# A change to a kernel

A Trainium2 kernel in Tile for eight cores. Each change is traced through the code before it is run; then its result is given, and at the end why.

## The inputs

From the reference program:

~~~python
kernel_name = 'mk_sandwich_d1_jaxref_r8_7ac624'
~~~

The reference program's inputs, by name, type and shape, before any split over the cores:

~~~text
L0_attn_hidden_states: bfloat16 [4, 256, 512]
L0_attn_Wq: bfloat16 [4096, 512]
L0_attn_Wk_down: bfloat16 [256, 512]
L0_attn_Wv_down: bfloat16 [256, 512]
L0_attn_Wk_up: bfloat16 [1024, 256]
L0_attn_Wv_up: bfloat16 [1024, 256]
L0_attn_Wo: bfloat16 [512, 4096]
L0_ffn_gate_w: bfloat16 [16, 512]
L0_ffn_w_gate_up: bfloat16 [16, 256, 512]
L0_ffn_w_down: bfloat16 [16, 512, 128]
L0_ffn_shared_w_gate_up: bfloat16 [1024, 512]
L0_ffn_shared_w_down: bfloat16 [512, 512]
~~~

## The kernel

This version passes the check below.

~~~python
from contextlib import ExitStack
from concourse import mybir
import concourse.bass as bass
from concourse.masks import make_identity
from concourse.libnrt import PhysicalAddress, get_dma_mask_from_physical, logical_to_physical_core_id
BF = mybir.dt.bfloat16
F32 = mybir.dt.float32
ALU = mybir.AluOpType
ACTF = mybir.ActivationFunctionType
AX = mybir.AxisListType
PLAN = """
Qm00 Km0 Qe00/a Qm01 Ke0/v S010 Qe01/a Vm1 R010/v S000 E010/a Qm10 Ve1/v R000/v E000/a Qm11 Qe10/v S011 Km1
R011/v Qe11/a Vm0 E011/a Ke1/v S100 S111 R100/v Qm20 Ve0/a E100/a C01/v C00/v N011/v N010/p Qm21 R111/v N000/p
Qm31 Qe20/a Qe21/v E111/a C10/v N100/p T011 Qe31/v S200 T000 Qm30 X011/v X000/a R200/v E200/a S311 Qe30/v O00
T100 T010 Y00/v S300 X010/a C20/v R300/v W00 N200/p E300/a X100/v O01 R311/v T200 O10 Y01/v E311/a S310 S210
C30/v R310/v W01 N300/p X200/a R210/v E310/a O20 T300 Y10/v S110 E210/a S211 X300/v W10 C31/v R110/v N311/p
Y20/a R211/v O30 E110/a W20 N310/p Y30/v E211/a C11/v W30 N111/v N110/v C21/v N210/v T111 send0/a xch0 T310
N211/v T110 X310/a X111/v T311 X110/v T211 X311/v T210 X211/a O11 X210/v O31 z0/v Y11/a O21 L10/v Y31/a W11
Y21/a L20/v p10/p W21 m10/p L30/v x10/v p20/p W31 m20/p hn00/v hn01/v hf00 send1/a xch1 hf01 he00/v he01/v za1
fix0/p lg0 U00 g10/v th0/a tab/a z1 U04 g20/v L11/v sl00/a Bm00 sl04/a U01 L21/v p11/p Be00/a A04/v m11/p
M00/p U02 L31/v sl01/a x11/v p21/p m21/p A00/v sl02/a Dz04 hn10/v hn11/a Bm01 M01/v hf10 fix1/p hf11 A01/v
Be01/a U03 he11/v he10/v M02/v A02/v lg1 U14 sl03/a g11/v th1/a pick/p U11 sl14/a M03/v g21/v A03/v Bm10 A14/v
sl11/a U13 Be10/v M11/v U10 A11/v sl13/a Bm11 sl10/a U12 Be11/a M10/v A10/v M13/v Dz14 sl12/a A13/v Dp0 M12/v
A12/v Dp3 Dp2 Dp1 send2/a Do2 xch2 Do0 Do1 Do3 z2
"""
EPS = 1e-5
SCALE = 1.0 / (128.0 ** 0.5)
ALL8 = [list(range(8))]
def input_shard_spec():
    return {
        "L0_attn_hidden_states": (("core_a", "core_b"), None, None),
        "L0_attn_Wq": ("hbm", None),
        "L0_attn_Wk_up": ("hbm", None),
        "L0_attn_Wv_up": ("hbm", None),
        "L0_attn_Wo": (None, "hbm"),
        "L0_ffn_w_gate_up": ("hbm", None, None),
        "L0_ffn_w_down": ("hbm", None, None),
        "L0_ffn_shared_w_down": (None, "hbm"),
    }
def phys_of(arm, rank):
    return logical_to_physical_core_id(arm.logical - arm.logical % 8 + rank, arm.node_id_4)
def n_engines(arm, src, dst):
    return bin(get_dma_mask_from_physical(phys_of(arm, src) % 128, phys_of(arm, dst))).count("1")
def route(arm, dst_rank):
    phys = phys_of(arm, dst_rank)
    pa = PhysicalAddress.from_phys(phys, node_id=arm.node_id_4)
    return dict(pid=pa.pnc, routing_id=pa.rid, dma_engine_mask=get_dma_mask_from_physical(int(arm) % 128, phys))
def kernel(tc, ins, outs):
    nc = tc.nc
    x = ins["L0_attn_hidden_states"]
    wq, wkd, wvd = ins["L0_attn_Wq"], ins["L0_attn_Wk_down"], ins["L0_attn_Wv_down"]
    wku, wvu, wo = ins["L0_attn_Wk_up"], ins["L0_attn_Wv_up"], ins["L0_attn_Wo"]
    gw, wgu, wdn = ins["L0_ffn_gate_w"], ins["L0_ffn_w_gate_up"], ins["L0_ffn_w_down"]
    sgu, sdn = ins["L0_ffn_shared_w_gate_up"], ins["L0_ffn_shared_w_down"]
    out = outs[0]
    with tc.sbuf_pool(name="const", bufs=1) as cp, tc.sbuf_pool(name="wts", bufs=1) as wp, \
            tc.sbuf_pool(name="act", bufs=1) as ap, tc.sbuf_pool(name="work", bufs=3) as kp, ExitStack() as stack:
        x_sb = [ap.tile([128, 512], BF, name=f"x_sb{c}") for c in range(2)]
        nc.sync.dma_start(out=x_sb[0][:], in_=x[0, 0:128, :])
        nc.sync.dma_start(out=x_sb[1][:], in_=x[0, 128:256, :])
        gw_nat = wp.tile([16, 512], BF, name="gw_nat")
        nc.gpsimd.dma_start(out=gw_nat[:], in_=gw[:, :])
        own = nc.sync.partition_id() % 2
        wkdT = wp.tile([128, 4, 256], BF, name="wkdT")
        wvdT = wp.tile([128, 4, 256], BF, name="wvdT")
        nc.sync.dma_start_transpose(out=wkdT[:], in_=wkd[:, :])
        nc.sync.dma_start_transpose(out=wvdT[:], in_=wvd[:, :])
        wkuT = wp.tile([128, 2, 512], BF, name="wkuT")
        wvuT = wp.tile([128, 2, 512], BF, name="wvuT")
        wq01 = [wp.tile([128, 4, 512], BF, name=f"wqT{g}") for g in range(2)]
        wq23 = wp.tile([128, 4, 1024], BF, name="wqT23")
        wo_2 = [wp.tile([128, 8, 512], BF, name=f"woT{g}") for g in range(2)]
        wqT = [wq01[0][:], wq01[1][:], wq23[:, :, 0:512], wq23[:, :, 512:1024]]
        woT = [wo_2[g // 2][:, (g % 2) * 4:(g % 2) * 4 + 4, :] for g in range(4)]
        nc.sync.dma_start_transpose(out=wq01[0][:], in_=wq[0:512, :])
        nc.sync.dma_start_transpose(out=wkuT[:], in_=wku[:, :])
        nc.sync.dma_start_transpose(out=wvuT[:], in_=wvu[:, :])
        nc.sync.dma_start_transpose(out=wq01[1][:], in_=wq[512:1024, :])
        nc.sync.dma_start_transpose(out=wq23[:], in_=wq[1024:2048, :])
        for g in range(2):
            nc.sync.dma_start_transpose(out=wo_2[g][:], in_=wo[:, g * 1024:(g + 1) * 1024])
        gwT = wp.tile([128, 4, 16], BF, name="gwT")
        sguT = wp.tile([128, 4, 512], BF, name="sguT")
        sdnT = wp.tile([128, 2, 512], BF, name="sdnT")
        wgu_f = wgu.rearrange("e i h -> (e i) h")
        wdn_f = wdn.rearrange("e h i -> (e h) i")
        wguT = [wp.tile([128, 4, n], BF, name=f"wguT{n}") for n in (1536, 512)]
        wdnT = [wp.tile([128, 1, 2048], BF, name=f"wdnT{n}") for n in range(2)]
        def load_gu(n):
            nc.sync.dma_start_transpose(out=wguT[n][:], in_=wgu_f[n * 1536:1536 + n * 512, :])
        def load_dn(n):
            nc.sync.dma_start_transpose(out=wdnT[n][:], in_=wdn_f[n * 2048:(n + 1) * 2048, :])
        def load_gs(n):
            nc.sync.dma_start_transpose(out=sguT[:, :, n * 256:(n + 1) * 256], in_=sgu[bass.ds(own * 256 + n * 512, 256), :])
        def load_sdn():
            nc.sync.dma_start_transpose(out=sdnT[:], in_=sdn[:, :])
        load_gu(0)
        ident = cp.tile([128, 128], BF, name="ident")
        make_identity(nc, ident[:])
        mask = cp.tile([128, 256], F32, name="mask")
        nc.gpsimd.memset(mask[:], 0.0)
        nc.gpsimd.affine_select(out=mask[:, 128:256], in_=mask[:, 128:256], compare_op=ALU.is_ge, fill=-1e9,
                                base=0, pattern=[[-1, 128]], channel_multiplier=1)
        iota16 = cp.tile([128, 16], F32, name="iota16")
        nc.gpsimd.iota(out=iota16[:], pattern=[[1, 16]], base=0, channel_multiplier=0,
                       allow_small_or_imprecise_dtypes=True)
        mhalf = cp.tile([128, 1], F32, name="mhalf")
        nc.gpsimd.memset(mhalf[:], -0.5)
        gid = nc.gpsimd.partition_id() % 2
        nc.gpsimd.remote_dma_hostgen_rebase()
        gath = [ap.tile([128, 8, 256], BF, name=f"gath{c}") for c in range(2)]
        for c in range(2):
            nc.gpsimd.memset(gath[c][:], 0.0)
        epsb = cp.tile([128, 1], F32, name="epsb")
        nc.vector.memset(epsb[:], EPS)
        zeros = cp.tile([128, 512], BF, name="zeros")
        nc.vector.memset(zeros[:], 0.0)
        scr = cp.tile([128, 3], F32, name="scr")
        rank = cp.tile([128, 2], BF, name="rank")
        nc.scalar.activation(out=scr[:, 2:3], in_=epsb[:], func=ACTF.Sqrt)
        vid = nc.vector.partition_id() % 2
        teid = nc.tensor.partition_id() % 2
        nc.vector.tensor_copy(out=rank[:, 0:1], in_=zeros[:, bass.ds(vid, 1)])
        ET = mybir.EngineType
        order = {ET.PE, ET.DVE, ET.Activation, ET.Pool}
        pp = stack.enter_context(tc.psum_pool(name="ps", bufs=1))
        ms = ExitStack()
        ms.enter_context(tc.manual_schedule(engines=order))
        def pair(name):
            return pp.tile([128, 2, 512], F32, name=name, tag="y")
        y2b = pair("y")
        y = [y2b[:, c, :] for c in range(2)]
        def wide(name, dt=F32):
            return pp.tile([128, 512], dt, name=name, tag="mm", bufs=4)
        def warm(n):
            wps = wide("wps")
            for _ in range(n):
                nc.tensor.matmul(wps[:], lhsT=zeros[:, 0:128], rhs=zeros[:], start=True, stop=True)
        warm(5)
        fill = wide("fill")
        nc.tensor.matmul(fill[:, 0:128], lhsT=zeros[:, 0:128], rhs=zeros[:, bass.ds(teid, 128)], start=True, stop=True)
        warm(3)
        st = kp.tile([128, 2, 6], F32, name="x_st")
        mv = kp.tile([128, 2, 2], F32, name="x_mv")
        sd = [kp.tile([128, 1], F32, name="x_sd", bufs=2) for c in range(2)]
        rs = [kp.tile([128, 1], F32, name="x_rs", bufs=2) for c in range(2)]
        xn = [kp.tile([128, 512], BF, name="xn", bufs=2) for c in range(2)]
        xT = ap.tile([128, 4, 256], BF, name="xT")
        def x_stats(c):
            nc.vector.bn_aggr(out=mv[:, c, :], in_=st[:, c, :])
            nc.scalar.activation(out=sd[c][:], in_=mv[:, c, 1:2], func=ACTF.Sqrt, bias=epsb[:])
        def x_norm(c):
            if c:
                nc.vector.reciprocal(out=rs[c][:], in_=sd[c][:])
            nc.vector.tensor_scalar(out=xn[c][:], in0=x_sb[c][:], scalar1=mv[:, c, 0:1], scalar2=rs[c][:],
                                    op0=ALU.subtract, op1=ALU.mult)
        def x_flip(c):
            tp = pp.tile([128, 4, 128], BF, name="tp", tag="mm", bufs=4)
            for k in range(4):
                nc.tensor.transpose(tp[:, k, :], xn[c][:, k * 128:(k + 1) * 128], ident[:])
            eng = nc.vector.tensor_copy if c else nc.scalar.copy
            eng(out=xT[:, :, c * 128:(c + 1) * 128], in_=tp[:])
        nc.vector.bn_stats(out=st[:, 0, :], in_=x_sb[0][:])
        x_stats(0)
        nc.vector.bn_stats(out=st[:, 1, :], in_=x_sb[1][:])
        nc.vector.reciprocal(out=rs[0][:], in_=sd[0][:])
        x_stats(1)
        x_norm(0)
        gwp = pp.tile([128, 4, 16], BF, name="gwp", tag="s", bufs=2)
        for k in range(4):
            nc.tensor.transpose(gwp[:, k, :], gw_nat[:, k * 128:(k + 1) * 128], ident[0:16, 0:16])
        x_flip(0)
        x_norm(1)
        x_flip(1)
        warm(2)
        nc.vector.tensor_copy(out=gwT[:], in_=gwp[:])
        nc.scalar.activation(out=scr[:, 0:1], in_=epsb[:], func=ACTF.Exp)
        mxs = ap.tile([128, 2], F32, name="mxs")
        vxe = ap.tile([128, 2], F32, name="vxe")
        xc = [ap.tile([128, 512], F32, name=f"xc{c}") for c in range(2)]
        nc.gpsimd.tensor_copy(out=mxs[:], in_=mv[:, :, 0])
        nc.gpsimd.tensor_scalar(out=vxe[:], in0=mv[:, :, 1], scalar1=EPS, scalar2=None, op0=ALU.add)
        for c in range(2):
            nc.gpsimd.tensor_scalar(out=xc[c][:], in0=x_sb[c][:], scalar1=mxs[:, c:c + 1], scalar2=None, op0=ALU.subtract)
        iota8 = cp.tile([128, 8], F32, name="iota8")
        nc.gpsimd.tensor_copy(out=iota8[:], in_=iota16[:, bass.ds(gid * 8, 8)])
        cmpT = ap.tile([128, 4, 8, 32], BF, name="cmpT")
        xTv = xT[:].rearrange("p k (m jh jp) -> p k jp jh m", jh=4, jp=2)
        for half in range(2):
            lat = pp.tile([128, 4, 4, 32], F32, name="lat", tag="mm", bufs=4)
            for hq in range(4):
                hk = half * 4 + hq
                for k in range(4):
                    for q in range(4):
                        jp, w = q // 2, q % 2
                        wd = wvdT if w else wkdT
                        nc.tensor.matmul(lat[q * 32:(q + 1) * 32, :, hq, :],
                                         lhsT=wd[:, k, hk * 32:(hk + 1) * 32],
                                         rhs=xTv[:, k, jp], start=(k == 0), stop=(k == 3),
                                         tile_position=(0, q * 32))
            eng = nc.scalar.copy if half else nc.vector.tensor_copy
            eng(out=cmpT[:, :, half * 4:half * 4 + 4, :], in_=lat[:])
        kT = ap.tile([128, 4, 256], BF, name="kT")
        v_sb = ap.tile([128, 2, 512], BF, name="v_sb")
        got = [ap.tile([128, 512], BF, name=f"got{c}") for c in range(3)]
        y_sb = [ap.tile([128, 512], BF, name=f"y_sb{c}") for c in range(3)]
        x1 = ap.tile([128, 2, 512], F32, name="x1")
        x1o = ap.tile([128, 512], F32, name="x1o")
        zx = ap.tile([128, 512], F32, name="zx")
        hn = [[ap.tile([128, 256], BF, name=f"hn{c}{h}") for h in range(2)] for c in range(2)]
        hT = [[ap.tile([128, 2, 128], BF, name=f"hT{c}{h}") for h in range(2)] for c in range(2)]
        mixB = [ap.tile([128, 8, 128], BF, name=f"mixB{c}") for c in range(2)]
        aT = [ap.tile([128, 2, 2, 128], BF, name=f"aT{q}") for q in range(5)]
        t = {}
        n_down = [0, 0]
        n_act = [0]
        def small(name, n=1, dt=F32):
            return kp.tile([128, n], dt, name=name, bufs=2)
        def move(e, out, in_):
            return (nc.scalar.copy if e == "a" else nc.vector.tensor_copy)(out=out, in_=in_)
        def ps(tag, shape, dt=F32):
            return pp.tile(shape, dt, name="ps_" + tag, tag=tag, bufs=4 if tag == "mm" else 2)
        def Km(e, hp):
            p = t["K", hp] = ps("mm", [128, 2, 256])
            for i in range(2):
                h = hp * 2 + i
                for c in range(2):
                    nc.tensor.matmul(p[:, i, :], lhsT=wkuT[:, c, h * 128:(h + 1) * 128],
                                     rhs=cmpT[:, c].rearrange("p a b -> p (a b)"), start=(c == 0), stop=(c == 1))
        def Ke(e, hp):
            move(e, kT[:, hp * 2:hp * 2 + 2, :], t["K", hp][:])
        def Vm(e, s):
            p = t["V", s] = ps("mm", [128, 512])
            for c in range(2):
                nc.tensor.matmul(p[:], lhsT=cmpT[:, 2 + c, s * 4:s * 4 + 4, :].rearrange("p a b -> p (a b)"),
                                 rhs=wvuT[:, c, :], start=(c == 0), stop=(c == 1))
        def Ve(e, s):
            move(e, v_sb[:, s, :], t["V", s][:])
        def Qm(e, g, hp):
            if ("q", g) not in t:
                t["q", g] = kp.tile([128, 2, 4, 128], BF, name="qT", bufs=4)
            p = t["Q", g, hp] = ps("mm", [128, 2, 256])
            for i in range(2):
                h = hp * 2 + i
                for k in range(4):
                    nc.tensor.matmul(p[:, i, :], lhsT=wqT[g][:, k, h * 128:(h + 1) * 128], rhs=xT[:, k, :],
                                     start=(k == 0), stop=(k == 3))
        def Qe(e, g, hp):
            move(e, t["q", g][:, :, hp * 2:hp * 2 + 2, :].rearrange("p c i t -> p i c t"),
                 t["Q", g, hp][:].rearrange("p i (c t) -> p i c t", c=2))
        def S(e, g, c, b):
            n, per = 128 * (c + 1), 4 // (c + 1)
            if ("P", g, c) not in t:
                t["P", g, c] = kp.tile([128, 4, n], BF, name="P", tag=f"P{c}", bufs=4)
                t["sum", g, c] = kp.tile([128, 4], F32, name="sums", tag="sums", bufs=8)
                t["max", g, c] = kp.tile([128, 4], F32, name="nmax", tag="nmax", bufs=8)
            p = t["S", g, c, b] = ps("s", [128, per, n])
            for i in range(per):
                nc.tensor.matmul(p[:, i, :], lhsT=t["q", g][:, c, b * per + i, :], rhs=kT[:, g, 0:n], start=True, stop=True)
        def R(e, g, c, b):
            n, per = 128 * (c + 1), 4 // (c + 1)
            sm = t["sm", g, c, b] = kp.tile([128, per, n], F32, name="sm", tag="sm", bufs=6)
            for i in range(per):
                h = b * per + i
                nc.vector.tensor_tensor_reduce(out=sm[:, i, :], in0=t["S", g, c, b][:, i, :], in1=mask[:, 256 - n:256],
                                               scale=-SCALE, scalar=3.0e38, op0=ALU.add, op1=ALU.min,
                                               accum_out=t["max", g, c][:, h:h + 1])
        def E(e, g, c, b):
            per = 4 // (c + 1)
            for i in range(per):
                h = b * per + i
                nc.scalar.activation(out=t["P", g, c][:, h, :], in_=t["sm", g, c, b][:, i, :], func=ACTF.Exp, scale=-1.0,
                                     bias=t["max", g, c][:, h:h + 1], accum_out=t["sum", g, c][:, h:h + 1])
        def C(e, g, c):
            rec = t["rec", g, c] = kp.tile([128, 4], F32, name="rec", tag="rec", bufs=8)
            nc.vector.reciprocal(out=rec[:], in_=t["sum", g, c][:])
        def N(e, g, c, b):
            n, per = 128 * (c + 1), 4 // (c + 1)
            p, rec = t["P", g, c], t["rec", g, c]
            if e == "p":
                hs = slice(b * per, (b + 1) * per)
                r_b = rec[:, hs].rearrange("p (h o) -> p h o", o=1).broadcast_to([128, per, n])
                nc.gpsimd.tensor_tensor(out=p[:, hs, :], in0=p[:, hs, :], in1=r_b, op=ALU.mult)
                return
            for h in range(b * per, (b + 1) * per):
                nc.vector.tensor_scalar(out=p[:, h, :], in0=p[:, h, :], scalar1=rec[:, h:h + 1], scalar2=None, op0=ALU.mult)
        def T(e, g, c, s):
            p = t["T", g, c, s] = ps("mm", [128, 4, 128], BF)
            for h in range(4):
                nc.tensor.transpose(p[:, h, :], t["P", g, c][:, h, s * 128:(s + 1) * 128], ident[:])
        def X(e, g, c, s):
            o = t["PT", g, c, s] = kp.tile([128, 512], BF, name="PT", tag="PT", bufs=6)
            move(e, o[:], t["T", g, c, s][:].rearrange("p h t -> p (h t)"))
        def O(e, g, c):
            p = t["O", g, c] = ps("mm", [128, 512])
            for s in range(c + 1):
                nc.tensor.matmul(p[:], lhsT=v_sb[:, s, g * 128:(g + 1) * 128], rhs=t["PT", g, c, s][:],
                                 start=(s == 0), stop=(s == c))
        def Y(e, g, c):
            o = t["oT", g, c] = kp.tile([128, 512], BF, name="oT", tag="oT", bufs=8)
            move(e, o[:], t["O", g, c][:])
        def W(e, g, c):
            o = t["oT", g, c]
            if g == 3:
                nc.vector.memset(got[c][:, 0:2], 0.0)
            for h in range(4):
                mm = nc.tensor.matmul(y[c][:], lhsT=o[:, h * 128:(h + 1) * 128], rhs=woT[g][:, h, :],
                                      start=(g == 0 and h == 0), stop=(g == 3 and h == 3))
                if c and ("send", 0) in t:
                    tc.declare_no_dep(mm.ins, t["send", 0].ins, reason="the other bank of the pair")
        def send(e, c):
            t["send", c] = move(e, y_sb[c][:], yd()[:, 0, :] if c == 2 else y[c][:])
        def xch(e, c):
            ms.close()
            with tc.collective(replica_groups=ALL8, shared_outs=[got[c][:]], sems=1, alternate_barrier_sems=True) as cc:
                (recv,) = cc.sems
                n_inc = set()
                for arm in tc.SwitchCoreId([ET.Pool], n=256):
                    kw = route(arm, arm.logical % 8 ^ 1)
                    n_inc.add(bin(kw["dma_engine_mask"]).count("1"))
                    cc.remote_dma(got[c][:], y_sb[c][:], remote_sem=recv, **kw)
                cc.wait_inc(recv, n_inc.pop(), acquire=[got[c][:]])
            if c == 0:
                load_gs(0)
                load_gs(1)
            elif c == 1:
                load_sdn()
                load_gu(1)
                load_dn(0)
                load_dn(1)
            ms.enter_context(tc.manual_schedule(engines=order))
        def zs_bank():
            if "zb" not in t:
                t["zb"] = pair("zb")
            return t["zb"]
        def za(e, c):
            y[c] = zs_bank()[:, 1, :]
            nc.tensor.matmul(y[c][:], lhsT=ident[:], rhs=y_sb[c][:], start=True, stop=False)
        def z(e, c):
            if e == "v":
                y[c] = ap.tile([128, 512], F32, name=f"zs{c}")
                nc.vector.tensor_tensor(out=y[c][:], in0=y_sb[c][:], in1=got[c][:], op=ALU.add)
                return
            nc.tensor.matmul(yd()[:, 1, :] if c == 2 else y[c][:], lhsT=ident[:], rhs=got[c][:], start=False, stop=True)
        def L1(e, c):
            stz, mvz, ve = small("stz", 6), small("mvz", 2), small("ve")
            t["mvz", c], t["ve", c] = mvz, ve
            nc.vector.bn_stats(out=stz[:], in_=y[c][:])
            nc.vector.bn_aggr(out=mvz[:], in_=stz[:])
            nc.vector.tensor_scalar(out=ve[:], in0=mvz[:, 1:2], scalar1=EPS, scalar2=None, op0=ALU.add)
        def p1(e, c):
            t["rsz", c] = small("rsz")
            nc.gpsimd.tensor_tensor(out=t["rsz", c][:], in0=t["ve", c][:], in1=mhalf[:], op=ALU.pow)
        def L2(e, c):
            t["cov", c] = small("cov")
            nc.vector.tensor_tensor_reduce(out=zx[:], in0=y[c][:], in1=xc[c][:], scale=2.0 / 512, scalar=0.0,
                                           op0=ALU.mult, op1=ALU.add, accum_out=t["cov", c][:])
        def L3(e, c):
            u, rsz = small("u"), t["rsz", c]
            t["v1e", c] = small("v1e")
            nc.vector.scalar_tensor_tensor(out=u[:], in0=t["mvz", c][:, 1:2], scalar=rsz[:], in1=t["cov", c][:],
                                           op0=ALU.mult, op1=ALU.add)
            nc.vector.scalar_tensor_tensor(out=t["v1e", c][:], in0=u[:], scalar=rsz[:], in1=vxe[:, c:c + 1],
                                           op0=ALU.mult, op1=ALU.add)
        def p2(e, c):
            t["rs1", c] = small("rs1")
            nc.gpsimd.tensor_tensor(out=t["rs1", c][:], in0=t["v1e", c][:], in1=mhalf[:], op=ALU.pow)
        def m1(e, c):
            t["m1", c] = small("m1")
            nc.gpsimd.tensor_scalar(out=t["m1", c][:], in0=t["mvz", c][:, 0:1], scalar1=t["rsz", c][:], scalar2=-1.0,
                                    op0=ALU.mult, op1=ALU.mult)
        def m2(e, c):
            t["m2", c] = small("m2")
            nc.gpsimd.tensor_mul(out=t["m2", c][:], in0=t["m1", c][:], in1=t["rs1", c][:])
        def x1_(e, c):
            nc.vector.scalar_tensor_tensor(out=x1[:, c, :], in0=y[c][:], scalar=t["rsz", c][:], in1=xc[c][:],
                                           op0=ALU.mult, op1=ALU.add)
        def hn_(e, c, h):
            o, x = hn[c][h][:], x1[:, c, h * 256:(h + 1) * 256]
            if e == "a":
                nc.scalar.activation(out=o, in_=x, func=ACTF.Identity, scale=t["rs1", c][:], bias=t["m2", c][:])
            else:
                nc.vector.tensor_scalar(out=o, in0=x, scalar1=t["m1", c][:], scalar2=t["rs1", c][:],
                                        op0=ALU.add, op1=ALU.mult)
        def fix(e, c):
            shz = small("shz")
            nc.gpsimd.tensor_add(out=shz[:], in0=t["m1", c][:], in1=mxs[:, c:c + 1])
            nc.gpsimd.tensor_scalar(out=x1[:, c, :], in0=x1[:, c, :], scalar1=shz[:], scalar2=None, op0=ALU.add)
        def pick(e):
            nc.gpsimd.tensor_copy(out=x1o[:], in_=x1[:, bass.ds(gid, 1), :].rearrange("p a d -> p (a d)"))
        def hf(e, c, h):
            p = t["h", c, h] = ps("s", [128, 2, 128], BF)
            for k in range(2):
                nc.tensor.transpose(p[:, k, :], hn[c][h][:, k * 128:(k + 1) * 128], ident[:])
        def he(e, c, h):
            move(e, hT[c][h][:], t["h", c, h][:])
        def lg(e, c):
            p = t["lg", c] = ps("s", [128, 16])
            for k in range(4):
                nc.tensor.matmul(p[:], lhsT=hT[c][k // 2][:, k % 2, :], rhs=gwT[:, k, :], start=(k == 0), stop=(k == 3))
        def g1(e, c):
            m8, i8 = small("m8", 8), small("i8", 8, mybir.dt.uint32)
            dlt, i8f = small("dlt"), small("i8f", 2)
            eq = [small(f"eq{i}", 8) for i in range(2)]
            t["dlt", c] = dlt
            nc.vector.max(out=m8[:], in_=t["lg", c][:])
            nc.vector.max_index(out=i8[:], in_max=m8[:], in_values=t["lg", c][:])
            nc.vector.tensor_sub(out=dlt[:], in0=m8[:, 0:1], in1=m8[:, 1:2])
            nc.vector.tensor_copy(out=i8f[:], in_=i8[:, 0:2])
            for i in range(2):
                nc.vector.tensor_scalar(out=eq[i][:], in0=iota8[:], scalar1=i8f[:, i:i + 1], scalar2=0.5,
                                        op0=ALU.is_equal, op1=ALU.mult)
            for name, op in (("eqd", ALU.subtract), ("eqs", ALU.add)):
                t[name, c] = small(name, 8)
                nc.vector.tensor_tensor(out=t[name, c][:], in0=eq[0][:], in1=eq[1][:], op=op)
        def th(e, c):
            t["th", c] = small("th")
            nc.scalar.activation(out=t["th", c][:], in_=t["dlt", c][:], func=ACTF.Tanh, scale=0.5)
        def g2(e, c):
            mxb = t["mix", c] = small("mxb", 8, BF)
            nc.vector.scalar_tensor_tensor(out=mxb[:], in0=t["eqd", c][:], scalar=t["th", c][:], in1=t["eqs", c][:],
                                           op0=ALU.mult, op1=ALU.add)
        def tab(e):
            nc.scalar.activation(out=scr[:, 1:2], in_=epsb[:], func=ACTF.Silu)
        def Bm(e, c, n):
            p = t["B", c, n] = ps("mm", [128, 4, 128])
            for i in range(4):
                nc.tensor.matmul(p[:, i, :], lhsT=t["mix", c][:, n * 4 + i:n * 4 + i + 1].broadcast_to([128, 128]), rhs=ident[:],
                                 start=True, stop=True)
        def Be(e, c, n):
            move(e, mixB[c][:, n * 4:n * 4 + 4, :], t["B", c, n][:])
        def U(e, c, q):
            p = t["U", c, q] = zs_bank()[:, 0, :].rearrange("p (j t) -> p j t", j=4) if (c, q) == (0, 4) else ps("mm", [128, 4, 128])
            w = sguT[:] if q == 4 else wguT[q // 3][:, :, (q % 3) * 512:(q % 3) * 512 + 512]
            for j in range(4):
                src = j if q == 4 else (0, 2, 1, 3)[j]
                for k in range(4):
                    nc.tensor.matmul(p[:, j, :], lhsT=w[:, k, src * 128:(src + 1) * 128], rhs=hT[c][k // 2][:, k % 2, :],
                                     start=(k == 0), stop=(k == 3))
        def sl(e, c, q):
            o = t["sl", c, q] = kp.tile([128, 2, 128], BF, name="sl", bufs=6)
            nc.scalar.activation(out=o[:], in_=t["U", c, q][:, 0:2, :], func=ACTF.Silu)
        def M(e, c, q):
            s = t["sl", c, q]
            eng = nc.gpsimd if e == "p" else nc.vector
            eng.tensor_tensor(out=s[:], in0=s[:], in1=mixB[c][:, 2 * q:2 * q + 2, :], op=ALU.mult)
        def A(e, c, q):
            slot = vid if c else 1 - vid
            nc.vector.tensor_tensor(out=aT[q][:, :, bass.ds(slot, 1), :].rearrange("p n a t -> p n (a t)"),
                                    in0=t["U", c, q][:, 2:4, :], in1=t["sl", c, q][:], op=ALU.mult)
            n_act[0] += 1
            if n_act[0] == 10:
                seen = small("seen")
                nc.vector.tensor_copy(out=seen[:], in_=x1o[:, 0:1])
        def yd():
            if "yd" not in t:
                t["yd"] = pair("yd")
            return t["yd"]
        def w_dn(q, n):
            return sdnT[:, n, :] if q == 4 else wdnT[q // 2][:, 0, (q % 2 * 2 + n) * 512:(q % 2 * 2 + n + 1) * 512]
        def Dz(e, c, q):
            slot, d = teid if c else 1 - teid, yd()
            for n in range(2):
                nc.tensor.matmul(d[:, bass.ds(slot, 1), :].rearrange("p a d -> p (a d)"),
                                 lhsT=aT[q][:, n, bass.ds(slot, 1), :].rearrange("p a t -> p (a t)"),
                                 rhs=w_dn(q, n), start=(("Dz", c) not in t and n == 0), stop=False)
            t["Dz", c] = True
        def down(slot, q):
            for n in range(2):
                n_down[slot] += 1
                mm = nc.tensor.matmul(yd()[:, slot, :], lhsT=aT[q][:, n, slot, :], rhs=w_dn(q, n), start=False,
                                      stop=(slot == 0 and n_down[slot] == 2 * 4))
                if slot and ("send", 2) in t:
                    tc.declare_no_dep(mm.ins, t["send", 2].ins, reason="the other bank of the pair")
        def Dp(e, q):
            down(0, q)
        def Do(e, q):
            if n_down[1] == 0:
                nc.vector.memset(got[2][:, 0:2], 0.0)
            down(1, q)
        fns = dict(Km=Km, Ke=Ke, Vm=Vm, Ve=Ve, Qm=Qm, Qe=Qe, S=S, R=R, E=E, C=C, N=N, T=T, X=X, O=O, Y=Y, W=W, send=send,
                   xch=xch, za=za, z=z, L1=L1, p1=p1, L2=L2, L3=L3, p2=p2, m1=m1, m2=m2, hf=hf, he=he, lg=lg, g1=g1,
                   th=th, g2=g2, tab=tab, U=U, sl=sl, Bm=Bm, Be=Be, M=M, A=A, Dp=Dp, Dz=Dz, Do=Do, fix=fix, pick=pick, x1=x1_, hn=hn_)
        for op in PLAN.split():
            op, _, e = op.partition("/")
            name = max((f for f in fns if op.startswith(f)), key=len)
            n0_ = nc.get_next_instruction_name()
            fns[name](e, *(int(d) for d in op[len(name):]))
            print("OPMAP", op, n0_, nc.get_next_instruction_name(), flush=True)
        nc.scalar.activation(out=scr[:, 2:3], in_=epsb[:], func=ACTF.Sqrt)
        y2 = yd()[:, 1, :]
        for c in range(2):
            nc.vector.memset(gath[c][:, 0, 0:2], 0.0)
        stf = kp.tile([128, 6], F32, name="stf")
        mvf = kp.tile([128, 2], F32, name="mvf")
        nmf, sdf, rsf = small("nmf"), small("sdf"), small("rsf")
        cen = [ap.tile([128, 256], F32, name=f"cen{c}") for c in range(2)]
        res_t = ap.tile([128, 2, 256], BF, name="res")
        res = [res_t[:, c, :] for c in range(2)]
        nc.vector.bn_stats(out=stf[:], in_=y2[:])
        nc.vector.bn_aggr(out=mvf[:], in_=stf[:])
        nc.scalar.activation(out=sdf[:], in_=mvf[:, 1:2], func=ACTF.Sqrt, bias=epsb[:])
        nc.scalar.mul(out=nmf[:], in_=mvf[:, 0:1], mul=-1.0)
        nc.vector.tensor_scalar(out=cen[0][:], in0=y2[:, 0:256], scalar1=mvf[:, 0:1], scalar2=None, op0=ALU.subtract)
        nc.scalar.activation(out=cen[1][:], in_=y2[:, 256:512], func=ACTF.Identity, bias=nmf[:])
        nc.vector.reciprocal(out=rsf[:], in_=sdf[:])
        for c in range(2):
            nc.vector.scalar_tensor_tensor(out=res[c], in0=cen[c][:], scalar=rsf[:],
                                           in1=x1o[:, c * 256:(c + 1) * 256], op0=ALU.mult, op1=ALU.add)
        ms.close()
        PIECES = [(c, slice(a * 64, a * 64 + 64)) for c in range(2) for a in range(2)]
        with tc.collective(replica_groups=ALL8, shared_outs=[g_[:] for g_ in gath], sems=4, alternate_barrier_sems=True) as cc:
            for arm in tc.SwitchCoreId([ET.Pool], n=256):
                r = arm.logical % 8
                if r:
                    for i, (c, rows) in enumerate(PIECES):
                        cc.remote_dma(gath[c][rows, r, :], res_t[rows, c, :], remote_sem=cc.sems[i], **route(arm, 0))
                else:
                    cc.wait_entry_barrier(synchronizes=[g_[:] for g_ in gath])
                    for i, (c, rows) in enumerate(PIECES):
                        cc.wait_inc(cc.sems[i], sum(n_engines(arm, s, 0) for s in range(1, 8)), acquire=[gath[c][rows]])
        outv = out.rearrange("b (a p) d -> p (b a) d", a=2)
        nc.scalar.dma_start(out=outv[:, 0, :], in_=res_t[:].rearrange("p c d -> p (c d)"))
        for c, rows in PIECES:
            nc.sync.dma_start(out=outv[rows, 1:8, c * 256:(c + 1) * 256], in_=gath[c][rows, 1:8, :])
~~~

## The check

Each version is built for the chip and then run in the instruction-level simulator with its race detector on. The run must end, and the outputs must be finite and agree with the reference within bounds. A version can fail by a data race, a semaphore race, a deadlock, NaN or inf, wrong values, a read of memory that it has not written, or a refusal by the build. The simulator fills memory that was never written with NaN and refuses most reads of bytes that still belong to an earlier tile. Tile gives a tile its slot at its first write; tiles of one tag take their slots in the order in which the code first writes them, while other ready work may be reordered; a deadlock over slots is found when the kernel is built.

## Change 1, to the kernel above

~~~diff
--- before.py
+++ after.py
@@ -333,19 +333,28 @@
             if "zb" not in t:
                 t["zb"] = pair("zb")
             return t["zb"]
+        halves = ([], [])
+        def half(k, inst):
+            for other in halves[1 - k]:
+                tc.declare_no_dep(inst.ins, other.ins, reason="the other bank of the pair")
+            halves[k].append(inst)
         def za(e, c):
             y[c] = zs_bank()[:, 1, :]
-            nc.tensor.matmul(y[c][:], lhsT=ident[:], rhs=y_sb[c][:], start=True, stop=False)
+            half(1, nc.tensor.matmul(y[c][:], lhsT=ident[:], rhs=y_sb[c][:], start=True, stop=False))
         def z(e, c):
             if e == "v":
                 y[c] = ap.tile([128, 512], F32, name=f"zs{c}")
                 nc.vector.tensor_tensor(out=y[c][:], in0=y_sb[c][:], in1=got[c][:], op=ALU.add)
                 return
-            nc.tensor.matmul(yd()[:, 1, :] if c == 2 else y[c][:], lhsT=ident[:], rhs=got[c][:], start=False, stop=True)
+            mm = nc.tensor.matmul(yd()[:, 1, :] if c == 2 else y[c][:], lhsT=ident[:], rhs=got[c][:], start=False, stop=True)
+            if c == 1:
+                half(1, mm)
         def L1(e, c):
             stz, mvz, ve = small("stz", 6), small("mvz", 2), small("ve")
             t["mvz", c], t["ve", c] = mvz, ve
-            nc.vector.bn_stats(out=stz[:], in_=y[c][:])
+            i = nc.vector.bn_stats(out=stz[:], in_=y[c][:])
+            if c:
+                half(1, i)
             nc.vector.bn_aggr(out=mvz[:], in_=stz[:])
             nc.vector.tensor_scalar(out=ve[:], in0=mvz[:, 1:2], scalar1=EPS, scalar2=None, op0=ALU.add)
         def p1(e, c):
@@ -353,8 +362,10 @@
             nc.gpsimd.tensor_tensor(out=t["rsz", c][:], in0=t["ve", c][:], in1=mhalf[:], op=ALU.pow)
         def L2(e, c):
             t["cov", c] = small("cov")
-            nc.vector.tensor_tensor_reduce(out=zx[:], in0=y[c][:], in1=xc[c][:], scale=2.0 / 512, scalar=0.0,
-                                           op0=ALU.mult, op1=ALU.add, accum_out=t["cov", c][:])
+            i = nc.vector.tensor_tensor_reduce(out=zx[:], in0=y[c][:], in1=xc[c][:], scale=2.0 / 512, scalar=0.0,
+                                               op0=ALU.mult, op1=ALU.add, accum_out=t["cov", c][:])
+            if c:
+                half(1, i)
         def L3(e, c):
             u, rsz = small("u"), t["rsz", c]
             t["v1e", c] = small("v1e")
@@ -373,8 +384,10 @@
             t["m2", c] = small("m2")
             nc.gpsimd.tensor_mul(out=t["m2", c][:], in0=t["m1", c][:], in1=t["rs1", c][:])
         def x1_(e, c):
-            nc.vector.scalar_tensor_tensor(out=x1[:, c, :], in0=y[c][:], scalar=t["rsz", c][:], in1=xc[c][:],
-                                           op0=ALU.mult, op1=ALU.add)
+            i = nc.vector.scalar_tensor_tensor(out=x1[:, c, :], in0=y[c][:], scalar=t["rsz", c][:], in1=xc[c][:],
+                                               op0=ALU.mult, op1=ALU.add)
+            if c:
+                half(1, i)
         def hn_(e, c, h):
             o, x = hn[c][h][:], x1[:, c, h * 256:(h + 1) * 256]
             if e == "a":
@@ -435,19 +448,25 @@
             for j in range(4):
                 src = j if q == 4 else (0, 2, 1, 3)[j]
                 for k in range(4):
-                    nc.tensor.matmul(p[:, j, :], lhsT=w[:, k, src * 128:(src + 1) * 128], rhs=hT[c][k // 2][:, k % 2, :],
-                                     start=(k == 0), stop=(k == 3))
+                    i = nc.tensor.matmul(p[:, j, :], lhsT=w[:, k, src * 128:(src + 1) * 128],
+                                         rhs=hT[c][k // 2][:, k % 2, :], start=(k == 0), stop=(k == 3))
+                    if (c, q) == (0, 4):
+                        half(0, i)
         def sl(e, c, q):
             o = t["sl", c, q] = kp.tile([128, 2, 128], BF, name="sl", bufs=6)
-            nc.scalar.activation(out=o[:], in_=t["U", c, q][:, 0:2, :], func=ACTF.Silu)
+            i = nc.scalar.activation(out=o[:], in_=t["U", c, q][:, 0:2, :], func=ACTF.Silu)
+            if (c, q) == (0, 4):
+                half(0, i)
         def M(e, c, q):
             s = t["sl", c, q]
             eng = nc.gpsimd if e == "p" else nc.vector
             eng.tensor_tensor(out=s[:], in0=s[:], in1=mixB[c][:, 2 * q:2 * q + 2, :], op=ALU.mult)
         def A(e, c, q):
             slot = vid if c else 1 - vid
-            nc.vector.tensor_tensor(out=aT[q][:, :, bass.ds(slot, 1), :].rearrange("p n a t -> p n (a t)"),
-                                    in0=t["U", c, q][:, 2:4, :], in1=t["sl", c, q][:], op=ALU.mult)
+            i = nc.vector.tensor_tensor(out=aT[q][:, :, bass.ds(slot, 1), :].rearrange("p n a t -> p n (a t)"),
+                                        in0=t["U", c, q][:, 2:4, :], in1=t["sl", c, q][:], op=ALU.mult)
+            if (c, q) == (0, 4):
+                half(0, i)
             n_act[0] += 1
             if n_act[0] == 10:
                 seen = small("seen")
~~~

### Trace

1. The diff, hunk by hunk.
 - `halves` and `half(k, inst)` are new. They call `tc.declare_no_dep` on pairs made of one instruction from each list.
 - `za`: the identity matmul into `zs_bank()[:, 1, :]` joins list 1.
 - `z`: the matmul is bound to `mm` and joins list 1 when `c == 1`.
 - `L1`, `L2`, `x1_`: the DVE readers of `y[c]` join list 1 when `c` is 1.
 - `U`: the 16 matmuls of (0, 4) join list 0.
 - `sl` and `A`: the ACT and DVE readers of `t["U", 0, 4]` join list 0.
 - No shape, operand, pool tag, buffer count, semaphore or PLAN entry is altered.

2. Names. The text has `for half in range(2):` much earlier, in the same function. That loop makes `half` an integer and ends before `def half`. Does anything after the `def` use the integer? The only uses are `half * 4` and `if half` inside the `lat` loop, which is finished by then. `i` in `U`, `sl`, `A`, `L1`, `L2` and `x1_` is a local; `U` loops over `j` and `k`, so nothing is clobbered. `A` does not use `i` afterwards. `halves` is only read and appended to, so no nonlocal is needed.

3. Return values. `inst.ins` is already taken from a matmul in `W` and from an ACT copy in `send` (`t["send", 0].ins`, issued with `/a`). The new uses are `bn_stats`, `tensor_tensor_reduce`, `scalar_tensor_tensor`, `tensor_tensor` and `activation`. Their builders are not printed. `move` returns either engine's result in one form, which makes the same form likely for the others.

4. Order of calls in PLAN: `send1/a xch1 ... za1 ... U00 ... z1 U04 g20/v L11/v sl00/a Bm00 sl04/a U01 L21/v ... A04/v ... x11/v ... A00/v sl02/a Dz04`. Lists by hand:
 - `za1`: list 1 = 1 entry; list 0 is empty, so no declaration.
 - `z1`: list 1 = 2 entries, still no declaration.
 - `U04`: first matmul (j=0, k=0) is declared against `za1` and `z1`; a middle one (j=2, k=1) the same; the last (j=3, k=3) the same. List 0 = 16.
 - `L11`: declared against 16 matmuls. List 1 = 3.
 - `sl04`: declared against `za1`, `z1`, `L11`. List 0 = 17.
 - `L21`: against 17. List 1 = 4.
 - `A04`: against 4. List 0 = 18.
 - `x11`: against 18. List 1 = 5.
 `z0/v`, `L10`, `L20` and `x10` have c = 0 and stay out. `z2` has c = 2 and stays out. `U14`, `sl14` and `A14` have c = 1 and stay out.

5. Are the two lists truly disjoint? `pair` gives `[128, 2, 512]` F32, 4096 bytes per partition, two banks of 2048 bytes. PSUM tiles are padded to banks, so the tile starts on a bank boundary. List 1 touches `[:, 1, :]`, bytes 2048 to 4095. List 0 touches `zs_bank()[:, 0, :]` viewed as (j t) with j=4, t=128: 512 floats, bytes 0 to 2047. `sl04` reads j 0 to 1 and `A04` reads j 2 to 3, both in the first bank. No address or bank is common.

6. Bank collision. PE may write bank 0 (U04) while DVE reads bank 1 (L11), and ACT may read bank 0 (sl04) while DVE reads bank 1 (L21). The Trainium skill's page on PSUM puts a collision at one bank and quadrant touched by two engines at once; pairings on different banks ran clean. So these overlaps are legal.

7. Written bits. `za1` has `start=True` and clears bank 1 only; `z1` with `start=False` adds there. The U04 groups each start with `k == 0` and clear bank 0 only; finished groups keep their data. That same page limits the zero region to the one bank holding the output, so U04 between `z1` and `L11` does not disturb the sum.

8. Is a needed edge lost? Needed pairs: `z1` to `L11`, both in list 1; `z1` to `L21` and `x11`, both in list 1; U04 to `sl04` and U04 to `A04`, both in list 0. `half` only loops over `halves[1 - k]`, so no same-list pair is named. Could the tracker hold only the newest PE access of the tile, U04's last matmul, and let it stand in for `z1` in L11's edges? Then dropping it would leave L11 unordered behind `z1`. U04 writes other bytes than `z1`, so an access history keyed by overlap must keep `z1` as the writer of what L11 reads. The tracker's code is not printed. This is the place where the declaration could expose more than intended; the visible lines do not show such a loss.

9. Same-engine pairs. `za1`, `z1` and U04 are all on PE, whose matmuls start and complete in program order. `L11`, `L21`, `A04` and `x11` are all on DVE and only read PSUM; their outputs `stz`, `zx`, `t["cov", 1]`, `aT[4]` and `x1` are separate SBUF tiles. The edges from `sl04` to `A04` go through `t["sl", 0, 4]` and are untouched by a declaration between lists.

10. Slot turnover in. Tag `y` has one buffer: `y`, then `zb`, then `yd`. The first write of `zb` is `za1`, which must wait for `send0` and `send1`. Could U04 now write bank 0 before `send0` has read it? `za1` stands ahead of U04 on the same PE queue under `manual_schedule`, and its wait holds the queue, so the loss of any `za1` to U04 edge is harmless.

11. Slot turnover out. `yd` is first written by `Dz04`, a PE matmul with a register slot, which may hit either bank. It must wait for `sl04` (ACT) and `x11` (DVE, the last reader). The release of `zb` depends on all its accessors, and `half` names no instruction of `yd`, so this edge remains. `sl04` is covered again: `Dz04` reads `aT[4]` written by `A04`, which reads the output of `sl04`. `x11` stands before `Dz04` in PLAN and is an accessor of `zb`, hence included. A wait on DVE's tick for `x11` covers `L11`, `L21` and `A04`, which stand earlier in DVE's strict queue.

12. Deadlock and semaphores. Edges are only removed and PLAN keeps its order, so no new cycle arises. The exchanges, `sems=1` waits and barrier memsets are unchanged. All five list-1 calls and all list-0 calls lie between `xch1` and `send2`, inside one scheduling block.

13. Weighing. No certain fault was met. The riskiest access is `L11`'s `bn_stats` of bank 1 while U04 is being written in bank 0. It is closed by `for other in halves[1 - k]`, which keeps the edge to `z1`, and by the bank split of `pair`. The residual risk is a coarse tracker losing the `z1` edge, which would show as a data race. The forecast is a pass.

Verdict before the run: it passes the check (chance of passing: 83 in 100).

### Result

The version was refused by the build.

~~~text
ValueError: declare_no_dep: I-1763 -> I-1760 (reason: the other bank of the pair) is not allowed: it is a manual_schedule() region's issue order on P
~~~

## Trying a fix

The message refuses a declaration between I-1763 and I-1760, because that edge is the issue order of a `manual_schedule()` region on one engine; its name is cut after "P". In PLAN `z1` is followed directly by `U04`, both matmuls on PE, so the numbers likely belong to `U04`'s first matmul and to `z1`. `za1` lies over sixteen instructions earlier, so it is not the named partner. The line that set this off is `for other in halves[1 - k]`, which names every opposite entry whatever its engine. The same slip waits on DVE: `A04` directly follows `L21` there. The repair must skip pairs on one engine, whose queue orders them anyway, and keep the pairs across engines. `half` is the one place that sees all pairs; the callers only need to hand it the engine. DVE is the default, and the PE and ACT callers state theirs.

~~~diff
--- before.py
+++ after.py
@@ -335,11 +335,12 @@
             return t["zb"]
         halves = ([], [])
-        def half(k, inst):
-            for other in halves[1 - k]:
-                tc.declare_no_dep(inst.ins, other.ins, reason="the other bank of the pair")
-            halves[k].append(inst)
+        def half(k, inst, eng="v"):
+            for other, other_eng in halves[1 - k]:
+                if other_eng != eng:
+                    tc.declare_no_dep(inst.ins, other.ins, reason="the other bank of the pair")
+            halves[k].append((inst, eng))
         def za(e, c):
             y[c] = zs_bank()[:, 1, :]
-            half(1, nc.tensor.matmul(y[c][:], lhsT=ident[:], rhs=y_sb[c][:], start=True, stop=False))
+            half(1, nc.tensor.matmul(y[c][:], lhsT=ident[:], rhs=y_sb[c][:], start=True, stop=False), "t")
         def z(e, c):
             if e == "v":
@@ -349,5 +350,5 @@
             mm = nc.tensor.matmul(yd()[:, 1, :] if c == 2 else y[c][:], lhsT=ident[:], rhs=got[c][:], start=False, stop=True)
             if c == 1:
-                half(1, mm)
+                half(1, mm, "t")
         def L1(e, c):
             stz, mvz, ve = small("stz", 6), small("mvz", 2), small("ve")
@@ -452,10 +453,10 @@
                                          rhs=hT[c][k // 2][:, k % 2, :], start=(k == 0), stop=(k == 3))
                     if (c, q) == (0, 4):
-                        half(0, i)
+                        half(0, i, "t")
         def sl(e, c, q):
             o = t["sl", c, q] = kp.tile([128, 2, 128], BF, name="sl", bufs=6)
             i = nc.scalar.activation(out=o[:], in_=t["U", c, q][:, 0:2, :], func=ACTF.Silu)
             if (c, q) == (0, 4):
-                half(0, i)
+                half(0, i, "a")
         def M(e, c, q):
             s = t["sl", c, q]
~~~

No declaration between two PE or two DVE instructions remains, so no issue-order edge is named. Declarations remain from `L11`, `L21` and `x11` to the 16 matmuls, and from `sl04` to `za1`, `z1`, `L11` and `L21`; all cross engines and touch different banks. The refusal may have hidden a dependency history that keeps only the newest PE access, which would surface as a race at `L11`. The disjoint banks and the retained edge to `z1` make a pass the likelier outcome. Chance of passing: 84 in 100.

The patched version passed the check.

The pass confirms that skipping same-engine pairs removes the refusal; the patched version was not run on a chip. The patch cures the fault for the check. It gives up no overlap, since one engine's queue orders its own instructions, and the cross-engine declarations stay. No run tested PE and DVE pairs separately, so a refusal for `L21` and `A04` remains unproven. The forecast's list leaves out three cross-engine pairs: `sl04` with `x11`, and `A04` with `za1` and with `z1`. The pair of `sl04` and `L21` is declared from `L21`, which comes later in PLAN.

## Why change 1 failed

The message itself gives the deciding rule: `declare_no_dep` may not drop an edge that is "a manual_schedule() region's issue order". The PLAN loop runs inside `tc.manual_schedule(engines=order)`, and `order` holds `ET.PE` and `ET.DVE`. Before the change, `W` and `down` were safe because they pair a PE matmul with `send0/a` or `send2/a` on ACT. The loop in `half` meets `za1` first, so the declaration against it had likely been accepted; the run does not show that every same-engine pair is refused.

On a chip. The build refuses this version, so no program exists and nothing reaches a chip.

The trace in hindsight. Step 9 stopped short and step 12 went wrong. Step 9 listed the deciding pairs, "`za1`, `z1` and U04 are all on PE", and the DVE readers as well, but asked only whether their accesses would stay safe. It never asked whether a declaration between two instructions of one manually ordered queue may be made at all. Step 12 then said "Edges are only removed and PLAN keeps its order", assuming that the request and the fixed order could stand together.

Step 4 had already worked out what is most likely the refused call: the first matmul of `U04` "declared against `za1` and `z1`". Both older uses of `declare_no_dep` cross engines, while `half` had no engine test. Step 10 leaned on the fixed order, "under `manual_schedule`", to keep `za1` ahead of `U04`. It called the loss of the edge between them harmless and did not ask whether a declaration may name a pair on one manually ordered queue. Step 13 named a coarse tracker as the residual risk and left out a refusal of the declaration itself; the patched version passed with the cross-engine declarations in place, so that risk did not show. The bank arithmetic of step 5 and the list counts of step 4 hold.

To carry over. When a change adds `tc.declare_no_dep` inside a `manual_schedule` region, list the engine of both instructions in every pair the helper forms; a pair on one manually ordered engine can ask to drop the region's own issue order, and the build refuses such a request.
